# A change to a kernel

A Trainium2 kernel in Tile for eight cores. Each change is traced through the code before it is run; then its result is given, and at the end why.

## The inputs

From the reference program:

~~~python
kernel_name = 'mk_perceiver_d1_seqx_r4_c2b384'
~~~

The reference program's inputs, by name, type and shape, before any split over the cores:

~~~text
x: bfloat16 [32, 32, 256]
ctx_1024: bfloat16 [32, 257, 256]
L0_xattn_Wq: bfloat16 [256, 256]
L0_xattn_bq: bfloat16 [256]
L0_xattn_Wk: bfloat16 [256, 256]
L0_xattn_bk: bfloat16 [256]
L0_xattn_Wv: bfloat16 [256, 256]
L0_xattn_bv: bfloat16 [256]
L0_attn_Wq: bfloat16 [256, 1024]
L0_attn_Wk: bfloat16 [256, 1024]
L0_attn_Wv: bfloat16 [256, 1024]
L0_attn_Wo: bfloat16 [1024, 256]
L0_attn_W_feat: bfloat16 [64, 128]
L0_ffn_w1: bfloat16 [1024, 256]
L0_ffn_w2: bfloat16 [256, 1024]
~~~

## The kernel

This version passes the check below.

~~~python
from concourse import bass, mybir
from concourse.masks import make_identity
from concourse.kernels.custom_comms.mesh import tile_mesh_allgather_device
ACT = mybir.ActivationFunctionType
ALU = mybir.AluOpType
AX = mybir.AxisListType
BF = mybir.dt.bfloat16
I16 = mybir.dt.int16
F32 = mybir.dt.float32
GROUPS = [list(range(8))]
def input_shard_spec():
    core = ("core_a", "core_b", "hbm")
    return {"x": (core, None, None), "ctx_1024": (core, None, None),
            "L0_ffn_w1": (core, None), "L0_ffn_w2": (None, core)}
UNSCALED = 3
SCHEDULE = (
    "MB 3 | PW | P0 4 | LR | P1 2 | XR | XM | P2 5 | E1 D | P3 0 | E0 D | S1 A | V0 1 | E3 A | S0 D | L1 "
    "6 3 | VE0 A | S3 D | L0 2 4 | Xb1 | E2 D | L3 0 1 | Xa1 | S2 D | q0 3 | Xb0 | Aa1 5 | q1 | Ab1 | Xa0 "
    "| q2 | L2 6 3 | K1 | q3 | q4 D | Xb3 | q6 D | N1 4 | q5 D | Xa2 | Aa0 5 | Ya1 | Ab0 | q8 | V1 2 | "
    "Yb1 | Xa3 | K0 | Yc1 | Xb2 | N0 1 | Aa3 6 | Ya0 | Ab3 | VE1 A | Aa2 5 | Yb0 | Ab2 | K3 | T1 | K2 | "
    "N3 0 | Yc0 | Z1 A | N2 3 | Ya3 | T0 | Ya2 | W1 | Yb3 | Yb2 | Z0 A | Yc3 | GT | Yc2 | T3 | Z3 D | T2 "
    "| W0 | Z2 D | W3 | W2 "
)
def kernel(tc, ins, outs):
    nc = tc.nc
    x, ctx = ins["x"], ins["ctx_1024"]
    out = outs[0]
    with tc.sbuf_pool(name="w", bufs=1) as wp, tc.sbuf_pool(name="work", bufs=2) as sp, \
            tc.sbuf_pool(name="grp", bufs=4) as gp, tc.psum_pool(name="ps", bufs=1) as pp:
        def load(eng, name, shape, src):
            t = wp.tile(shape, BF, name=name)
            eng.dma_start(out=t[:], in_=src)
            return t
        def rows(ap):
            return ap.rearrange("(c p) d -> p c d", p=128)
        def small(name, n=1):
            return gp.tile([128, n], F32, name=name)
        def bank(i, shape, dt=F32):
            return pp.tile(shape, dt, name=f"b{i}")
        zero = wp.tile([128, 128], BF, name="zero")
        nc.vector.memset(zero[:], 0.0)
        xt = wp.tile([128, 256], BF, name="xt")
        wqx = wp.tile([128, 2, 256], BF, name="wqx")
        wkx = wp.tile([128, 2, 256], BF, name="wkx")
        wvx = wp.tile([128, 2, 256], BF, name="wvx")
        cx = wp.tile([128, 4, 2, 256], BF, name="cx")
        bq = wp.tile([128, 2, 1], BF, name="bq")
        w2 = wp.tile([128, 2, 128], BF, name="w2")
        ctx_pairs = [ctx[2 * h:2 * h + 2, 0:256, :].rearrange("b (p c) d -> p b (c d)", c=2) for h in range(2)]
        nc.scalar.preload_act_table_set("natural_log_exp_and_others")
        nc.sync.dma_start(out=cx[:, 0:2].rearrange("p b c d -> p b (c d)"), in_=ctx_pairs[0])
        nc.sync.dma_start(out=xt[:], in_=x[:, :, :].rearrange("b s d -> (b s) d"))
        nc.sync.dma_start(out=wqx[:], in_=rows(ins["L0_xattn_Wq"][:, :]))
        nc.sync.dma_start(out=wkx[:], in_=rows(ins["L0_xattn_Wk"][:, :]))
        nc.sync.dma_start(out=bq[:], in_=ins["L0_xattn_bq"][:].rearrange("(c p) -> p c", p=128).unsqueeze(2),
                          allow_slow_non_contiguous=True)
        nc.sync.dma_start(out=cx[:, 2:4].rearrange("p b c d -> p b (c d)"), in_=ctx_pairs[1])
        bv = load(nc.sync, "bv", [128, 256], ins["L0_xattn_bv"][:].partition_broadcast(128))
        w1 = load(nc.sync, "w1", [128, 256], ins["L0_ffn_w1"][:, :])
        nc.sync.dma_start(out=w2[:], in_=rows(ins["L0_ffn_w2"][:, :]))
        nc.sync.dma_start(out=wvx[:], in_=rows(ins["L0_xattn_Wv"][:, :]))
        wq = load(nc.sync, "wq", [128, 2, 1024], rows(ins["L0_attn_Wq"][:, :]))
        wk = load(nc.sync, "wk", [128, 2, 1024], rows(ins["L0_attn_Wk"][:, :]))
        wf = wp.tile([128, 128], BF, name="wf")
        for h in range(2):
            nc.sync.dma_start(out=wf[h * 64:(h + 1) * 64], in_=ins["L0_attn_W_feat"][:, :])
        idb = wp.tile([128, 128], BF, name="idb")
        make_identity(nc, idb[:])
        eps = wp.tile([128, 1], F32, name="eps")
        nc.gpsimd.memset(eps[:, 0:1], 1e-5)
        cl = load(nc.gpsimd, "cl", [4, 256], ctx[:, 256, :])
        mhalf = wp.tile([128, 1], F32, name="mhalf")
        nc.gpsimd.memset(mhalf[:], -0.5)
        idf = wp.tile([128, 128], F32, name="idf")
        make_identity(nc, idf[:])
        cmat = wp.tile([128, 2, 256], BF, name="cmat")
        nc.gpsimd.memset(cmat[:], -1.0 / 256)
        nc.gpsimd.affine_select(out=cmat[:], in_=cmat[:], compare_op=ALU.not_equal, fill=255.0 / 256, base=0,
                                pattern=[[128, 2], [-1, 256]], channel_multiplier=1)
        mcol = wp.tile([128, 1], BF, name="mcol")
        nc.gpsimd.memset(mcol[:], 1.0 / 256)
        blk = wp.tile([128, 4], BF, name="blk")
        nc.gpsimd.memset(blk[:], 1.0)
        nc.gpsimd.affine_select(out=blk[:], in_=blk[:], compare_op=ALU.is_ge, fill=0.0, base=0,
                                pattern=[[-32, 4]], channel_multiplier=1)
        nc.gpsimd.affine_select(out=blk[:], in_=blk[:], compare_op=ALU.is_ge, fill=0.0, base=31,
                                pattern=[[32, 4]], channel_multiplier=-1)
        mask = wp.tile([128, 32], BF, name="mask")
        nc.gpsimd.memset(mask[:], 1.0)
        for b in range(4):
            r = slice(b * 32, b * 32 + 32)
            nc.gpsimd.affine_select(out=mask[r], in_=mask[r], compare_op=ALU.is_ge, fill=0.0, base=0,
                                    pattern=[[1, 32]], channel_multiplier=-1)
        nhalf = wp.tile([128, 128], BF, name="nhalf")
        nc.gpsimd.memset(nhalf[:], -0.5)
        ones = wp.tile([128, 128], F32, name="ones")
        nc.gpsimd.memset(ones[:], 1.0)
        vext = wp.tile([128, 16, 65], BF, name="vext")
        nc.gpsimd.memset(vext[:, :, 64:65], 1.0)
        xpb = wp.tile([128, 256], F32, name="xpb")
        xpm = wp.tile([128, 1], F32, name="xpm")
        bvs = wp.tile([128, 1], F32, name="bvs")
        nxpm = wp.tile([128, 1], F32, name="nxpm")
        xpc = wp.tile([128, 256], F32, name="xpc")
        nc.gpsimd.tensor_tensor(xpb[:], xt[:], bv[:], ALU.add)
        sums = wp.tile([128, 2], F32, name="sums")
        allsums = wp.tile([128, 8, 2], F32, name="allsums")
        wtm = wp.tile([128, 4, 128], BF, name="wtm")
        wta = wp.tile([128, 8, 4, 128], BF, name="wta")
        x1c = wp.tile([128, 256], F32, name="x1c")
        x1m = wp.tile([128, 1], F32, name="x1m")
        x2m = wp.tile([128, 1], F32, name="x2m")
        x2 = wp.tile([128, 256], F32, name="x2")
        every = wp.tile([128, 8, 256], BF, name="every")
        xc3 = wp.tile([128, 257], F32, name="xc3")
        nc.gpsimd.memset(xc3[:, 256:257], 1e-5 * 1e-5 ** 0.5)
        ac, dv = nc.scalar.copy, nc.vector.tensor_copy
        def warm(tile, n, cols=512):
            for _ in range(n):
                nc.tensor.matmul(tile[:, 0:cols], lhsT=zero[:],
                                 rhs=zero[:].unsqueeze(1).to_broadcast([128, cols // 128, 128]), start=True, stop=True)
        def transpose256(src, b, evac):
            pt = bank(b, [128, 2, 128], BF)
            for c in range(2):
                nc.tensor.transpose(pt[:, c], src[:, c * 128:(c + 1) * 128], idb[:])
            dst = sp.tile([128, 2, 128], BF, name="xnt")
            evac(dst[:], pt[:])
            return dst
        def stats(src):
            st = small("st", 6)
            nc.vector.bn_stats(st[:], src)
            mv = small("mv", 2)
            nc.vector.bn_aggr(mv[:], st[:])
            lg = small("lg")
            nc.scalar.activation(lg[:], mv[:, 1:2], ACT.Ln, bias=eps[:])
            rs = small("rs")
            nc.scalar.activation(rs[:], lg[:], ACT.Exp, scale=-0.5)
            xc = sp.tile([128, 256], BF, name="xc")
            nc.vector.tensor_scalar(xc[:], src, mv[:, 0:1], None, ALU.subtract)
            return rs, xc, mv
        def scaled(xc, rs):
            xn = sp.tile([128, 256], BF, name="xn")
            nc.vector.tensor_scalar(xn[:], xc[:], rs[:], None, ALU.mult)
            return xn
        ENGINES = {mybir.EngineType.PE, mybir.EngineType.Activation, mybir.EngineType.DVE}
        with tc.manual_schedule(engines=ENGINES):
            junkp = pp.tile([128, 512], F32, name="pacc")
            warm(junkp, 6)
            rs1, xc1, mv1 = stats(xt[:])
            ctxt = wp.tile([128, 2, 4, 258], BF, name="ctxt")
            def ctx_t(b, i):
                pt = bank(i, [128, 2, 256], BF)
                for c in range(2):
                    for dc in range(2):
                        nc.tensor.transpose(pt[:, dc, c * 128:(c + 1) * 128], cx[:, b, c, dc * 128:(dc + 1) * 128], idb[:])
                return lambda evac: evac(ctxt[:, :, b, 0:256], pt[:])
            ctx_t(0, 3)(ac)
            ctx_t(1, 4)(dv)
            xn = scaled(xc1, rs1)
            mt = wp.tile([128, 2, 256], BF, name="mt")
            for dc in range(2):
                pm = bank(dc, [128, 256])
                for ec in range(2):
                    nc.tensor.matmul(pm[:], lhsT=wqx[:, ec, dc * 128:(dc + 1) * 128], rhs=wkx[:, ec],
                                     start=(ec == 0), stop=(ec == 1))
                ac(mt[:, dc], pm[:])
            xnt = transpose256(xn, 2, dv)
            pb = bank(6, [128, 2])
            for c in range(2):
                for ec in range(2):
                    nc.tensor.matmul(pb[:, c:c + 1], lhsT=wkx[:, ec, c * 128:(c + 1) * 128], rhs=bq[:, ec],
                                     start=(ec == 0), stop=(ec == 1))
            bqk = wp.tile([128, 2], F32, name="bqk")
            dv(bqk[:], pb[:])
            ctx_t(2, 3)(ac)
            ctx_t(3, 4)(dv)
            pq = [bank(5, [128, 128]), bank(0, [128, 128])]
            for c in (1, 0):
                for dc in range(2):
                    nc.tensor.matmul(pq[c][:], lhsT=mt[:, dc, c * 128:(c + 1) * 128], rhs=xnt[:, dc],
                                     start=(dc == 0), stop=(dc == 1))
            pt = bank(2, [128, 2, 4], BF)
            for dc in range(2):
                nc.tensor.transpose(pt[:, dc], cl[:, dc * 128:(dc + 1) * 128], idb[0:4, 0:4])
            qkt = sp.tile([128, 2, 128], BF, name="qkt")
            nc.scalar.activation(qkt[:, 1], pq[1][:], ACT.Identity, bias=bqk[:, 1:2])
            nc.vector.tensor_scalar(qkt[:, 0], pq[0][:], bqk[:, 0:1], None, ALU.add)
            ac(ctxt[:, :, :, 256], pt[:])
            nc.vector.reduce_sum(bvs[:], bv[:], axis=AX.X)
            nc.vector.tensor_scalar(nxpm[:], bvs[:], -1.0 / 256, mv1[:, 0:1], ALU.mult, ALU.subtract)
            ps = bank(1, [128, 257])
            for dc in range(2):
                for b in range(4):
                    nc.tensor.matmul(ps[b * 32:(b + 1) * 32], lhsT=qkt[:, dc, b * 32:(b + 1) * 32],
                                     rhs=ctxt[:, dc, b, 0:257], start=(dc == 0), stop=(dc == 1),
                                     tile_position=(0, b * 32), skip_group_check=True)
            for i, w in enumerate((w1[:], w2[:].rearrange("p a b -> p (a b)"))):
                jw = sp.tile([128, 256], BF, name="junk")
                nc.scalar.activation(jw[:], w, ACT.Abs, accum_out=sums[:, i:i + 1])
            tile_mesh_allgather_device(tc, allsums[:], sums[:], "R p f -> S p R f", replica_groups=GROUPS)
            wo = wp.tile([128, 8, 257], BF, name="wo")
            wos = wp.tile([128, 8, 128], F32, name="wos")
            nc.gpsimd.dma_start(out=wo[:, :, 0:256], in_=rows(ins["L0_attn_Wo"][:, :]))
            wv = load(nc.gpsimd, "wv", [128, 2, 1024], rows(ins["L0_attn_Wv"][:, :]))
            wtr = wp.tile([128, 4, 128], BF, name="wtr")
            ptw = bank(3, [128, 4, 128], BF)
            for c in range(4):
                nc.tensor.transpose(ptw[:, c], w1[:, c * 128:(c + 1) * 128] if c < 2 else w2[:, c - 2], idb[:])
            wvt = wp.tile([128, 2, 257], BF, name="wvt")
            pt = bank(4, [128, 2, 256])
            ptm = bank(2, [128, 2])
            for dc in range(2):
                for ec in range(2):
                    lhsT = wvx[:, ec, dc * 128:(dc + 1) * 128]
                    nc.tensor.matmul(pt[:, dc], lhsT=lhsT, rhs=cmat[:, ec], start=(ec == 0), stop=(ec == 1))
                    nc.tensor.matmul(ptm[:, dc:dc + 1], lhsT=lhsT, rhs=mcol[:], start=(ec == 0), stop=(ec == 1))
            warm(junkp, 1)
            xpcb = wp.tile([128, 256], BF, name="xpcb")
            nmx = small("nmx")
            nc.vector.reduce_max(nmx[:], ps[:], axis=AX.X, negate=True)
            dv(wtr[:], ptw[:])
            nc.vector.tensor_scalar(xpm[:], nxpm[:], -1.0, None, ALU.mult)
            pr = sp.tile([128, 257], BF, name="pr")
            zz = small("zz")
            nc.scalar.activation(pr[:], ps[:], ACT.Exp, bias=nmx[:], accum_out=zz[:])
            prm = sp.tile([128, 4], BF, name="prm")
            nc.vector.tensor_scalar(prm[:], blk[:], pr[:, 256:257], None, ALU.mult)
            pt2 = bank(5, [128, 3, 128], BF)
            for c in range(2):
                nc.tensor.transpose(pt2[:, c], pr[:, c * 128:(c + 1) * 128], idb[:])
            pt3 = bank(6, [128, 128], BF)
            nc.tensor.transpose(pt3[0:4], prm[:], idb[:])
            prt = sp.tile([128, 3, 128], BF, name="prt")
            rz = small("rz")
            nc.vector.reciprocal(rz[:], zz[:])
            pot = [bank(1, [128, 128]), bank(0, [128, 128])]
            pz = bank(3, [128, 128])
            nc.tensor.matmul(pz[:], lhsT=rz[:].to_broadcast([128, 128]), rhs=idf[:], start=True, stop=True)
            dv(prt[:, 0:2], pt2[:, 0:2])
            rzt = wp.tile([128, 128], F32, name="rzt")
            dv(rzt[:], pz[:])
            ac(wvt[:, :, 0:256], pt[:])
            ac(wvt[:, :, 256], ptm[:])
            ac(prt[0:4, 2], pt3[0:4])
            nc.scalar.activation(xpcb[:], xpb[:], ACT.Identity, bias=nxpm[:])
            yt = sp.tile([128, 2, 128], BF, name="yt")
            for dc in range(2):
                py = bank(2 + 3 * dc, [128, 128])
                for c in range(2):
                    for b in range(4):
                        nc.tensor.matmul(py[:, b * 32:(b + 1) * 32], lhsT=cx[:, b, c, dc * 128:(dc + 1) * 128],
                                         rhs=prt[:, c, b * 32:(b + 1) * 32], start=(c == 0 and b == 0),
                                         stop=False, skip_group_check=True)
                nc.tensor.matmul(py[:], lhsT=cl[:, dc * 128:(dc + 1) * 128], rhs=prt[0:4, 2], start=False,
                                 stop=True, skip_group_check=True)
                nc.vector.tensor_tensor(yt[:, dc], py[:], rzt[:], ALU.mult)
            for ec in range(2):
                nc.tensor.matmul(pot[ec][:], lhsT=xpcb[:, ec * 128:(ec + 1) * 128], rhs=idb[:], start=True, stop=False)
            for dc in range(2):
                for ec in range(2):
                    nc.tensor.matmul(pot[ec][:], lhsT=wvt[:, dc, ec * 128:(ec + 1) * 128], rhs=yt[:, dc], start=False,
                                     stop=(dc == 1))
            po = bank(6, [128, 257])
            for dc in range(2):
                nc.tensor.matmul(po[:], lhsT=yt[:, dc], rhs=wvt[:, dc], start=(dc == 0), stop=(dc == 1))
            warm(junkp, 1)
            xct = sp.tile([128, 2, 128], BF, name="xct")
            xsq = sp.tile([128, 2, 128], BF, name="xsq")
            dv(xct[:, 0], pot[0][:])
            ac(xct[:, 1], pot[1][:])
            nc.vector.tensor_tensor(xsq[:, 0], xct[:, 0], xct[:, 0], ALU.mult)
            nc.scalar.activation(xsq[:, 1], pot[1][:], ACT.Square)
            x1r = wp.tile([128, 256], F32, name="x1r")
            ac(x1r[:], po[:, 0:256])
            nc.scalar.activation(xpc[:], xpb[:], ACT.Identity, bias=nxpm[:])
            tot, sw, ri, swd = (wp.tile([128, 2], F32, name=n) for n in ("tot", "sw", "ri", "swd"))
            wi = wp.tile([128, 4, 128], I16, name="wi")
            lgt = wp.tile([128, 128], F32, name="lgt")
            rst = wp.tile([128, 128], F32, name="rst")
            xnt2 = wp.tile([128, 2, 128], BF, name="xnt2")
            pacc_bank = pp.tile([128, 512], F32, name="pacc")
            pacc, pacc2 = pacc_bank[:, 0:257], pacc_bank[:, 384:512]
            G = [dict() for _ in range(4)]
            pvs, q, wdone = {}, {}, []
            def op_R(name, s):
                if name == "MB" and s:
                    q["mb"] = s
                elif name == "MB":
                    s = q.pop("mb")
                    q["pm"] = bank(s[0], [128, 128])
                    for ec in range(2):
                        nc.tensor.matmul(q["pm"][:], lhsT=nhalf[:], rhs=xsq[:, ec], start=(ec == 0), stop=(ec == 1))
                elif name == "LR":
                    nc.scalar.activation(lgt[:], q["pm"][:], ACT.Ln, scale=-2.0 / 256, bias=eps[:])
                elif name == "PW":
                    nc.gpsimd.tensor_tensor(wos[:], wo[:, :, 0:128], wo[:, :, 128:256], ALU.add)
                    for n in (64, 32, 16, 8, 4, 2, 1):
                        nc.gpsimd.tensor_tensor(wos[:, :, 0:n], wos[:, :, 0:n], wos[:, :, n:2 * n], ALU.add)
                    nc.gpsimd.tensor_scalar(wo[:, :, 256], wos[:, :, 0], 1.0 / 256, None, ALU.mult)
                    nc.gpsimd.tensor_tensor(x1c[:], x1r[:], xpc[:], ALU.add)
                elif name == "XR":
                    nc.scalar.activation(rst[:], lgt[:], ACT.Exp, scale=-0.5)
                    nc.scalar.activation(x1m[:], po[:, 256:257], ACT.Identity, bias=xpm[:])
                else:
                    nc.vector.tensor_tensor(xnt2[:], xct[:], rst[:].unsqueeze(1).to_broadcast([128, 2, 128]), ALU.mult)
            def op_P(g, s, d):
                d["pqk"] = bank(s[0], [128, 2, 2, 128])
                for a, w in ((0, wq), (1, wk)):
                    for c in range(2):
                        cc = 2 * g + c
                        for dc in range(2):
                            nc.tensor.matmul(d["pqk"][:, a, c], lhsT=w[:, dc, cc * 128:(cc + 1) * 128],
                                             rhs=(xct if g < UNSCALED else xnt2)[:, dc], start=(dc == 0),
                                             stop=(dc == 1))
                    if "mb" in q:
                        op_R("MB", [])
            def op_E(g, s, d, eng):
                d["qk"] = gp.tile([128, 2, 2, 128], BF, name="qk")
                if g < UNSCALED:
                    nc.vector.tensor_tensor(d["qk"][:].rearrange("p a c t -> p (a c) t"),
                                            d["pqk"][:].rearrange("p a c t -> p (a c) t"),
                                            rst[:].unsqueeze(1).to_broadcast([128, 4, 128]), ALU.mult)
                else:
                    (dv if eng == "D" else ac)(d["qk"][:], d["pqk"][:])
            def op_S(g, s, d, eng):
                d["sq"] = gp.tile([128, 2, 2, 128], BF, name="sq")
                if eng == "A":
                    nc.scalar.activation(d["sq"][:], d["qk"][:], ACT.Square)
                else:
                    (nc.vector if eng == "D" else nc.gpsimd).tensor_tensor(d["sq"][:], d["qk"][:], d["qk"][:], ALU.mult)
            def op_L(g, s, d):
                d["pl"] = [bank(i, [128, 2, 2, 128]) for i in s]
                for w, name in ((wf, "qk"), (nhalf, "sq")):
                    for p in range(2):
                        r = slice(p * 64, p * 64 + 64)
                        nc.tensor.matmul(d["pl"][p][:], lhsT=w[r], rhs=d[name][r], start=(name == "qk"),
                                         stop=(name == "sq"))
            def op_X(g, s, d, p):
                d["ft", p] = gp.tile([128, 2, 2, 128], BF, name=f"ft{p}")
                nc.scalar.activation(d["ft", p][:], d["pl"][p][:], ACT.Exp)
            def op_A(g, s, d, p):
                if s:
                    d["pa"] = bank(s[0], [128, 4, 32])
                for c in range(2):
                    for b in range(4):
                        r = slice(b * 32, b * 32 + 32)
                        nc.tensor.matmul(d["pa"][r, c * 2 + p], lhsT=d["ft", p][:, 1, c, r], rhs=d["ft", p][:, 0, c, r],
                                         start=True, stop=True, tile_position=(0, b * 32), skip_group_check=True)
            def op_K(g, s, d):
                d["am"] = gp.tile([128, 4, 32], BF, name="am")
                nc.vector.tensor_tensor(d["am"][:], d["pa"][:], mask[:].unsqueeze(1).to_broadcast([128, 4, 32]), ALU.mult)
            def op_N(g, s, d):
                pn = bank(s[0], [128, 512])
                d["pn"] = pn[:, 0:260].rearrange("p (h e) -> p h e", h=4)
                d["pt"] = pn[:, 260:388].bitcast(BF).rearrange("p (c t) -> p c t", c=2)
                for h in range(4):
                    for b in range(4):
                        r = slice(b * 32, b * 32 + 32)
                        nc.tensor.matmul(d["pn"][r, h], lhsT=d["am"][r, h], rhs=vext[r, g * 4 + h], start=True,
                                         stop=True, tile_position=(b * 32, b * 32), skip_group_check=True)
            def op_Y(g, s, d, part):
                if part == 0:
                    d["dn"] = small("dn", 4)
                    nc.vector.tensor_scalar(d["dn"][:], d["pn"][:, :, 64], 128e-6, None, ALU.add)
                elif part == 1:
                    d["rd"] = small("rd", 4)
                    nc.vector.reciprocal(d["rd"][:], d["dn"][:])
                else:
                    d["y2"] = gp.tile([128, 4, 64], BF, name="y2")
                    nc.vector.tensor_tensor(d["y2"][:], d["pn"][:, :, 0:64],
                                            d["rd"][:].unsqueeze(2).to_broadcast([128, 4, 64]), ALU.mult)
            def op_T(g, s, d):
                for c in range(2):
                    nc.tensor.transpose(d["pt"][:, c], d["y2"][:, 2 * c:2 * c + 2], idb[:])
            def op_Z(g, s, d, eng):
                d["y2t"] = gp.tile([128, 2, 128], BF, name="y2t")
                (dv if eng == "D" else ac)(d["y2t"][:], d["pt"][:])
            def op_W(g, s, d):
                for c in range(2):
                    nc.tensor.matmul(pacc[:], lhsT=d["y2t"][:, c], rhs=wo[:, g * 2 + c],
                                     start=(not wdone and c == 0), stop=(len(wdone) == 3 and c == 1))
                wdone.append(g)
            def op_V(v, s):
                pvs[v] = bank(s[0], [128, 512])
                for dc in range(2):
                    nc.tensor.matmul(pvs[v][:], lhsT=xnt2[:, dc], rhs=wv[:, dc, v * 512:(v + 1) * 512],
                                     start=(dc == 0), stop=(dc == 1))
            def op_VE(v, eng):
                (dv if eng == "D" else ac)(vext[:, v * 8:(v + 1) * 8, 0:64], pvs[v][:].rearrange("p (h e) -> p h e", h=8))
            def op_q(i, s, eng):
                if i == 0:
                    q["psum"] = bank(s[0], [128, 2, 8])
                    nc.tensor.matmul(q["psum"][:], lhsT=ones[:], rhs=allsums[:].rearrange("p r w -> p w r"), start=True,
                                     stop=True)
                elif i == 1:
                    nc.vector.reduce_sum(tot[:], q["psum"][:], axis=AX.X)
                elif i == 2:
                    nc.vector.tensor_scalar(sw[:], tot[:], 1.0 / 262144, 1e-5, ALU.mult, ALU.max)
                elif i == 3:
                    nc.vector.reciprocal(ri[:], sw[:])
                elif i == 4:
                    nc.vector.tensor_scalar(swd[:], sw[:], 1.0 / 127, None, ALU.mult)
                elif i in (5, 6):
                    k = 2 * (i - 5)
                    nc.vector.tensor_scalar(wi[:, k:k + 2], wtr[:, k:k + 2], ri[:, i - 5:i - 4], None, ALU.mult)
                else:
                    nc.vector.tensor_scalar(wtm[:], wi[:], -1.0, 1.0, ALU.max, ALU.min)
            for item in SCHEDULE.split("|"):
                name, *slots = item.split()
                eng = slots.pop() if slots and not slots[-1].isdigit() else None
                slots = [int(i) for i in slots]
                g = int(name[-1]) if name[-1].isdigit() else 0
                if name == "F":
                    warm(pacc2, 2 * slots[0], 128)
                elif name == "GT":
                    nc.scalar.preload_act_table(ACT.Gelu)
                elif name in ("MB", "LR", "XR", "XM", "PW"):
                    op_R(name, slots)
                elif name[0] == "q":
                    op_q(g, slots, nc.gpsimd if eng == "P" else nc.vector)
                elif name[:2] == "VE":
                    op_VE(g, eng)
                elif name[0] == "V":
                    op_V(g, slots)
                elif name[0] in "ESZ":
                    {"E": op_E, "S": op_S, "Z": op_Z}[name[0]](g, slots, G[g], eng)
                elif name[0] in "XAY":
                    {"X": op_X, "A": op_A, "Y": op_Y}[name[0]](g, slots, G[g], "abc".index(name[1]))
                else:
                    {"P": op_P, "L": op_L, "K": op_K, "N": op_N, "T": op_T, "W": op_W}[name[0]](g, slots, G[g])
            nc.vector.scalar_tensor_tensor(xc3[:, 0:256], pacc[:, 0:256], pacc[:, 256:257], x1c[:], ALU.subtract,
                                           ALU.add)
            tile_mesh_allgather_device(tc, wta[:].rearrange("p r a b -> p r (a b)"), wtm[:].rearrange("p a b -> p (a b)"),
                                       "R p f -> S p R f", replica_groups=GROUPS)
            junkf = bank(6, [128, 512])
            warm(junkf, 3)
            am1 = small("am1")
            nc.vector.tensor_reduce(am1[:], xc3[:], axis=AX.X, op=ALU.max, apply_absolute_value=True)
            junk = sp.tile([128, 256], BF, name="junk")
            ssq = small("ssq")
            nc.scalar.activation(junk[:], xc3[:, 0:256], ACT.Square, scale=1.0 / 16, accum_out=ssq[:])
            rs3 = small("rs")
            nc.gpsimd.tensor_tensor(ssq[:], ssq[:], eps[:], ALU.add)
            nc.gpsimd.tensor_tensor(rs3[:], ssq[:], mhalf[:], ALU.pow)
            nc.scalar.activation(x2m[:], pacc[:, 256:257], ACT.Identity, bias=x1m[:])
            nc.scalar.activation(x2[:], xc3[:, 0:256], ACT.Identity, bias=x2m[:])
            k1 = small("k1")
            nc.vector.reciprocal(k1[:], am1[:])
            ai = sp.tile([128, 2, 128], I16, name="ai")
            at = sp.tile([128, 2, 128], BF, name="at")
            pts = []
            for c in range(2):
                nc.vector.tensor_scalar(ai[:, c], xc3[:, c * 128:(c + 1) * 128], k1[:], 127.0, ALU.mult, ALU.mult)
                pts.append(bank(4 * c, [128, 128], BF))
                nc.tensor.transpose(pts[c][:], ai[:, c].bitcast(BF), idb[:])
            for c in range(2):
                nc.vector.tensor_scalar(at[:, c], pts[c][:].bitcast(I16), -128.0, 127.0, ALU.max, ALU.min)
            g1 = small("g1")
            nc.vector.tensor_scalar(g1[:], am1[:], rs3[:], swd[:, 0:1], ALU.mult, ALU.mult)
            ge = sp.tile([128, 1024], BF, name="ge")
            am2 = gp.tile([128, 4], F32, name="am2")
            nc.gpsimd.memset(am2[:, 3:4], 1e-5)
            for v, (lo, hi_) in enumerate(((0, 2), (2, 5), (5, 8))):
                cols = slice(lo * 128, hi_ * 128)
                ph = bank(1 + v, [128, hi_ - lo, 128])
                for ic in range(2):
                    nc.tensor.matmul(ph[:], lhsT=at[:, ic], rhs=wta[:, lo:hi_, ic], start=(ic == 0), stop=(ic == 1))
                nc.scalar.activation(ge[:, cols], ph[:].rearrange("p a b -> p (a b)"), ACT.Gelu, scale=g1[:])
                nc.vector.tensor_reduce(am2[:, v:v + 1], ge[:, cols], axis=AX.X, op=ALU.max, apply_absolute_value=True)
            warm(junkf, 6)
            amh = small("amh")
            nc.vector.tensor_reduce(amh[:], am2[:], axis=AX.X, op=ALU.max)
            k2 = small("k2")
            nc.vector.reciprocal(k2[:], amh[:])
            hi = sp.tile([128, 8, 128], I16, name="hi")
            ht = sp.tile([128, 8, 128], BF, name="ht")
            po = bank(0, [128, 256])
            pts = []
            def quant(lo, hi_):
                nc.vector.tensor_scalar(hi[:, lo:hi_].rearrange("p a b -> p (a b)"), ge[:, lo * 128:hi_ * 128], k2[:],
                                        127.0, ALU.mult, ALU.mult)
                for ic in range(lo, hi_):
                    if ic % 2 == 0:
                        pts.append(bank((4, 5, 1, 2)[ic // 2], [128, 2, 128], BF))
                    nc.tensor.transpose(pts[ic // 2][:, ic % 2], hi[:, ic].bitcast(BF), idb[:])
            quant(0, 2)
            quant(2, 4)
            quant(4, 8)
            for v in range(4):
                r = slice(v * 2, v * 2 + 2)
                nc.vector.tensor_scalar(ht[:, r], pts[v][:].bitcast(I16), -128.0, 127.0, ALU.max, ALU.min)
                for ic in range(v * 2, v * 2 + 2):
                    nc.tensor.matmul(po[:], lhsT=ht[:, ic], rhs=wta[:, ic, 2:4], start=(ic == 0), stop=(ic == 7))
            osc = small("osc")
            nc.vector.tensor_scalar(osc[:], amh[:], swd[:, 1:2], None, ALU.mult)
            fin = sp.tile([128, 256], BF, name="fin")
            nc.vector.scalar_tensor_tensor(fin[:], po[:], osc[:], x2[:], ALU.mult, ALU.add)
        pieces = [slice(b * 32, b * 32 + 32) for b in range(4)]
        with tc.collective(replica_groups=GROUPS, shared_outs=[every[:]], sems=4) as cc:
            incs = [cc.remote_dma_broadcast_einops(every[r], fin[r], remote_sem=sem, repeat="R p f -> S p R f")
                    for r, sem in zip(pieces, cc.sems)]
            for r, sem, inc in zip(pieces, cc.sems, incs):
                cc.wait_inc(sem, inc, acquire=[every[r]])
        rows_out = out[:, :, :].rearrange("(r b) s d -> b s r d", r=8)
        for b, r in enumerate(pieces):
            (nc.scalar if b % 2 else nc.sync).dma_start(out=rows_out[b], in_=every[r])
~~~

## The check

Each version is built for the chip and then run in the instruction-level simulator with its race detector on. The run must end, and the outputs must be finite and agree with the reference within bounds. A version can fail by a data race, a semaphore race, a deadlock, NaN or inf, wrong values, a read of memory that it has not written, or a refusal by the build. The simulator fills memory that was never written with NaN and refuses most reads of bytes that still belong to an earlier tile. Tile gives a tile its slot at its first write; tiles of one tag take their slots in the order in which the code first writes them, while other ready work may be reordered; a deadlock over slots is found when the kernel is built.

## Change 1, to the kernel above

~~~diff
--- before.py
+++ after.py
@@ -272,7 +272,6 @@
             nc.scalar.activation(xsq[:, 1], pot[1][:], ACT.Square)
             x1r = wp.tile([128, 256], F32, name="x1r")
             ac(x1r[:], po[:, 0:256])
-            nc.scalar.activation(xpc[:], xpb[:], ACT.Identity, bias=nxpm[:])
             tot, sw, ri, swd = (wp.tile([128, 2], F32, name=n) for n in ("tot", "sw", "ri", "swd"))
             wi = wp.tile([128, 4, 128], I16, name="wi")
             lgt = wp.tile([128, 128], F32, name="lgt")
@@ -301,6 +300,7 @@
                 elif name == "XR":
                     nc.scalar.activation(rst[:], lgt[:], ACT.Exp, scale=-0.5)
                     nc.scalar.activation(x1m[:], po[:, 256:257], ACT.Identity, bias=xpm[:])
+                    nc.scalar.activation(xpc[:], xpb[:], ACT.Identity, bias=nxpm[:])
                 else:
                     nc.vector.tensor_tensor(xnt2[:], xct[:], rst[:].unsqueeze(1).to_broadcast([128, 2, 128]), ALU.mult)
             def op_P(g, s, d):
~~~

### Trace

1. The diff, hunk by hunk.
   - Hunk 1 deletes `nc.scalar.activation(xpc[:], xpb[:], ACT.Identity, bias=nxpm[:])`, which stood between `ac(x1r[:], po[:, 0:256])` and the `tot, sw, ri, swd` tiles. It touched SBUF tiles `xpc`, `xpb` and `nxpm`, with no PSUM bank and no explicit semaphore.
   - Hunk 2 adds the same line inside `op_R`, in the branch `elif name == "XR":`, after the `rst` and `x1m` activations.

2. Legality of the added line. `xpc` is `[128, 256]` F32 in pool `w`, `xpb` is `[128, 256]` F32 and `nxpm` is `[128, 1]` F32. ScalarE reads and writes SBUF, and a `[128, 1]` bias is the usual per-partition operand. Shape, dtype and engine are those of the deleted line. No tile is added, so space does not change.

3. Inputs of the added line. `xpb` is written by `nc.gpsimd.tensor_tensor(xpb[:], xt[:], bv[:], ALU.add)` before the scheduled region. `nxpm` is written by the VectorE `tensor_scalar` that reads `bvs` and `mv1[:, 0:1]`. Both precede the loop over `SCHEDULE` in program order, and the `xpcb` activation already reads both. Neither is rewritten later, so the values at the new place are the same.

4. Neighbours on ScalarE. The two activations before it in the branch write `rst` from `lgt`, and `x1m` from `po[:, 256:257]` in bank tag `b6`. The added line touches neither. In the old place its neighbours were the `x1r` copy and, later, the `LR` activation into `lgt`; neither reads `xpc`. ScalarE itself therefore loses no order. Identity is used beside Exp in the same branch already, and the Trainium skill's page on ScalarE activation LUTs says the cheap functions sit in every set.

5. Who reads `xpc`? The only reader printed is in the branch `elif name == "PW":`, namely `nc.gpsimd.tensor_tensor(x1c[:], x1r[:], xpc[:], ALU.add)`. The question is whether that read is traced before or after the moved write.

6. The loop by hand. `SCHEDULE.split("|")` gives:
   - Item 0 `MB 3`: name `MB`, slots `[3]`; `op_R` stores `q["mb"] = [3]`.
   - Item 1 `PW`: no slots, `eng` None, `op_R("PW", [])`. This emits the `wos` adds for n = 64, 32, 16, 8, 4, 2, 1, the `wo[:, :, 256]` column, and then `x1c = x1r + xpc`.
   - Item 2 `P0 4`: matmuls into bank 4, and after the first operand the deferred `MB` into bank 3.
   - Item 3 `LR`: `lgt` from `q["pm"]`.
   - Item 4 `P1 2`: matmuls into bank 2.
   - Item 5 `XR`: `rst`, `x1m`, and now `xpc`.
   - Item 6 `XM`: `xnt2`.
   - Last item `W2`: no use of `xpc`.
   The read is item 1 and the write is item 5, so the read comes four items earlier.

7. Could another line write `xpc` before item 1? After `xpc = wp.tile([128, 256], F32, name="xpc")` the name occurs only in the deleted line, in the `PW` add and in the added line. No memset and no DMA fills it. The name `xpcb` is a separate BF tile. Nothing writes the bytes under that name.

8. Could the scheduler place the ScalarE write first? Dependencies follow from the order in which accesses are traced. With the read traced first, the later write is write-after-read: it has to wait for the GpSimd add. GpSimd is outside `ENGINES`, but that frees only its place among other ready work and does not reverse a dependency. So this is an ordered pair and not a race, with the order fixed the wrong way round.

9. Is it a deadlock? The `PW` add needs `x1r`, written before the loop, and has no writer of `xpc` to wait for. `XR` waits on that add, which waits for nothing in `XR`. No cycle shows. A tile gets its slot at its first write, so at the read `xpc` has no written slot at all. The bytes are either refused as unwritten or, read anyway, are the NaN fill.

10. Consequence downstream. `x1c` feeds `xc3[:, 0:256]` in the `scalar_tensor_tensor` after the loop, then `am1`, `ssq`, `x2` and the output. NaN would spread through `xc3` and `x2` to the output, but the bad read is met before any of them.

11. Weighing. The moved ScalarE line is legal and its inputs are ready. The one certain fault is that `PW` at item 1 reads `xpc` while its sole write sits at item 5, and this holds on every schedule. The forecast is a read of memory never written, with NaN in the output only as its later effect.

Verdict before the run: it reads memory that it has not written, or goes out of bounds (chance of passing: 2 in 100).

### Result

The version read memory that it had not written, or went out of bounds.

~~~text
concourse.bass_interp.WorkerFailure: Worker process crashed during simulation: 3 (exit code 1), 5 (exit code 1)
Worker 3 raised RuntimeError: Attempt to read data for sbuf tensor xpc_178 (id: 35) accessed memory that's uninitialized
(The other workers' errors are in this exception's `raised`, and on stderr.)
~~~

## Trying a fix

Step 6 found this fault: worker 3's message names `xpc_178`, the tile `xpc` that `PW` (item 1) reads before `XR` (item 5) writes it. The `x1c` add must follow the moved write; placing it in `XR` keeps the move.

~~~diff
--- before.py
+++ after.py
@@ -297,9 +297,9 @@
                         nc.gpsimd.tensor_tensor(wos[:, :, 0:n], wos[:, :, 0:n], wos[:, :, n:2 * n], ALU.add)
                     nc.gpsimd.tensor_scalar(wo[:, :, 256], wos[:, :, 0], 1.0 / 256, None, ALU.mult)
-                    nc.gpsimd.tensor_tensor(x1c[:], x1r[:], xpc[:], ALU.add)
                 elif name == "XR":
                     nc.scalar.activation(rst[:], lgt[:], ACT.Exp, scale=-0.5)
                     nc.scalar.activation(x1m[:], po[:, 256:257], ACT.Identity, bias=xpm[:])
                     nc.scalar.activation(xpc[:], xpb[:], ACT.Identity, bias=nxpm[:])
+                    nc.gpsimd.tensor_tensor(x1c[:], x1r[:], xpc[:], ALU.add)
                 else:
                     nc.vector.tensor_tensor(xnt2[:], xct[:], rst[:].unsqueeze(1).to_broadcast([128, 2, 128]), ALU.mult)
~~~

The add now follows the write of `xpc`, and both precede the only reader of `x1c`, the `scalar_tensor_tensor` after the loop. `x1r` is ready earlier and stays unchanged. No tile, bank or announced count is added, and the operands and values equal those of the passing kernel. The remaining risk is an ordering effect of the later GpSimd instruction beside the gathers, which looks small because Tile tracks its operands. Chance of passing: 95 in 100.

The patched version passed the check.

The pass confirms that the `x1c` add works once it stands behind the moved write; it does not show a chip's behaviour, since the patched version was not run on one. The patch cures the fault and keeps the activation in `XR`. It gives up the add's place in `PW`: the add now waits for the `xpc` activation in `XR`. The printed code shows no other reader of `xpc`, so no other line has to follow the moved write.

## Why change 1 failed

The deciding rule, that memory never written may as a rule not be read, comes from the check. Dependencies follow traced order, so the write in `XR` can at most be held behind the earlier read and cannot feed it. In the kernel before the change, the activation stood ahead of the loop over `SCHEDULE` and fed the `PW` add.

A chip would be harmed too: by the code, `x1c` would take stale SBUF bytes and carry them through `xc3` into the output (not run).

The trace in hindsight. The forecast was right. Steps 5 to 7 decided it, and they hold: a recount of `SCHEDULE` from 0 gives the same places, and a search for `xpc` finds no further writer.

The result settles what step 9 left open, refusal of the read or NaN fill: the read was refused. The patched version passed with only the add's place changed, which fits step 8's account of traced order.

To carry over. When a write is moved into a branch that a schedule string dispatches, find every reader of the tile and compare the positions of both items in the string, because the order of the branches in the source says nothing about the order of emission.
